# A change to a kernel

A Trainium2 kernel in Tile for eight cores. Each change is traced through the code before it is run; then its result is given, and at the end why.

## The inputs

From the reference program:

~~~python
kernel_name = 'mk_seq_preln_d1_jaxref_r2_58f5d5'
~~~

The reference program's inputs, by name, type and shape, before any split over the cores:

~~~text
L0_attn_hidden_states: bfloat16 [4, 1024, 1024]
L0_attn_Wq: bfloat16 [1024, 1024]
L0_attn_bq: bfloat16 [1024]
L0_attn_Wk: bfloat16 [1024, 1024]
L0_attn_bk: bfloat16 [1024]
L0_attn_Wv: bfloat16 [1024, 1024]
L0_attn_bv: bfloat16 [1024]
L0_ffn_weight: bfloat16 [1024, 1024]
L0_ffn_scale_weight: bfloat16 [1024]
L0_ffn_bias: bfloat16 [1024]
~~~

## The kernel

This version passes the check below.

~~~python
import concourse.bass as bass
from concourse import mybir
from concourse.masks import make_identity
from concourse.kernels.custom_comms.mesh import (
    tile_mesh_allgather_device,
    tile_mesh_alltoall_device,
)
F32 = mybir.dt.float32
BF = mybir.dt.bfloat16
ALU = mybir.AluOpType
ACT = mybir.ActivationFunctionType
AX = mybir.AxisListType
GROUP = [list(range(8))]
HEADS = ("core_b", "hbm")
def input_shard_spec():
    return {
        "L0_attn_hidden_states": ("core_a", None, None),
        "L0_attn_Wq": (None, HEADS),
        "L0_attn_Wk": (None, HEADS),
        "L0_attn_Wv": (None, HEADS),
        "L0_attn_bq": (HEADS,),
        "L0_attn_bk": (HEADS,),
        "L0_attn_bv": (HEADS,),
    }
def kernel(tc, ins, outs):
    nc = tc.nc
    x = ins["L0_attn_hidden_states"]
    out = outs[0]
    P = 128
    with (
        tc.sbuf_pool(name="const", bufs=1) as cp,
        tc.sbuf_pool(name="work", bufs=1) as wp,
        tc.sbuf_pool(name="stream", bufs=3) as sp,
        tc.psum_pool(name="psum", bufs=2) as pp,
    ):
        def ps(tag, shape, dt, bufs):
            return pp.tile(shape, dt, name=tag, tag=tag, bufs=bufs)
        ident = cp.tile([P, P], BF, name="ident")
        make_identity(nc, ident[:])
        blk1 = cp.tile([P, 2, 2, 8], BF, name="blk1")
        nc.vector.memset(blk1[:], 0.0)
        for p in range(2):
            for m in range(2):
                for s in range(2):
                    c = 4 * p + 2 * m + s
                    nc.vector.memset(blk1[64 * s : 64 * s + 64, p, m, c : c + 1], 1.0)
        iota1 = cp.tile([P, 64], BF, name="iota1")
        nc.gpsimd.iota(iota1[:], pattern=[[1, 64]], base=1, channel_multiplier=0,
                       allow_small_or_imprecise_dtypes=True)
        mhalf = cp.tile([P, 8], F32, name="mhalf")
        nc.vector.memset(mhalf[:], -0.5)
        W = {}
        for k in "qkv":
            W[k] = cp.tile([P, 8, 256], BF, name="w" + k)
        def load_w(k):
            nc.scalar.dma_start(out=W[k][:], in_=ins["L0_attn_W" + k].rearrange("(a p) c -> p a c", p=P))
        def load_x(p, t):
            xx = sp.tile([P, 1024], BF, name="xt", tag="xt", bufs=4)
            nc.sync.dma_start(out=xx[:], in_=x[p, t * P : (t + 1) * P, :])
            return xx
        xt0 = [load_x(0, t) for t in range(4)]
        load_w("q")
        brow = cp.tile([P, 2, 2], BF, name="brow")
        with nc.allow_non_contiguous_dma(reason="small bias columns"):
            nc.scalar.dma_start(out=brow[:, 0, :], in_=ins["L0_attn_bq"].rearrange("(m p) -> p m", p=P))
            nc.scalar.dma_start(out=brow[:, 1, :], in_=ins["L0_attn_bk"].rearrange("(m p) -> p m", p=P))
        bcol = cp.tile([P, 2, 2], F32, name="bcol")
        nc.vector.tensor_copy(bcol[:], brow[:])
        load_w("k")
        load_w("v")
        pid = nc.sync.partition_id()
        col0 = (pid % 4) * 256
        bvb = cp.tile([P, 256], BF, name="bvb")
        fbb = cp.tile([P, 1024], BF, name="fbb")
        scl_b = cp.tile([P, 8], BF, name="scl_b")
        scl = cp.tile([P, 8], F32, name="scl")
        def layer_norm(src, dst):
            st = sp.tile([P, 2, 6], F32, name="st")
            for c in range(2):
                nc.vector.bn_stats(st[:, c, :], src[:, c * 512 : (c + 1) * 512])
            mv = sp.tile([P, 2], F32, name="mv")
            nc.vector.bn_aggr(mv[:], st[:])
            rs = sp.tile([P, 1], F32, name="rs")
            nc.gpsimd.tensor_scalar(rs[:], mv[:, 1:2], 1e-5, None, op0=ALU.add)
            rs2 = sp.tile([P, 1], F32, name="rs2")
            nc.gpsimd.tensor_tensor(rs2[:], rs[:], mhalf[:, 0:1], op=ALU.pow)
            nc.vector.tensor_scalar(dst, src, mv[:, 0:1], rs2[:, 0:1], op0=ALU.subtract, op1=ALU.mult)
        def transpose8(src, dst3, eng):
            tp = ps("tp", [P, 8, P], BF, 2)
            for a in range(8):
                nc.tensor.transpose(tp[:, a, :], src[:, a * P : (a + 1) * P], ident[:])
            if eng == 0:
                nc.vector.tensor_copy(dst3, tp[:])
            else:
                nc.scalar.copy(dst3, tp[:])
        pts = [cp.tile([P, 8, 256], BF, name=f"pt{i}") for i in range(2)]
        for t in pts:
            nc.gpsimd.memset(t[64:128, 0, 0:128], 0.0)
            nc.gpsimd.memset(t[0:64, 0, 128:256], 0.0)
        QA = cp.tile([65, 4, 1024], BF, name="QA")
        KA = cp.tile([65, 4, 1024], BF, name="KA")
        nc.gpsimd.memset(KA[64:65, :, :], 1.0)
        VAs = [cp.tile([P, 8, 4, 65], BF, name=f"VA{i}") for i in range(2)]
        for t in VAs:
            nc.gpsimd.memset(t[:, :, :, 64:65], 1.0)
        gblk = [cp.tile([P, P], BF, name=f"gblk{i}") for i in range(2)]
        for t in gblk:
            nc.gpsimd.memset(t[:], 0.0)
        def vkeys(j):
            return slice(j * P - 64, j * P + 64)
        def big(name):
            return sp.tile([P, 8, 1024], BF, name=name, tag="big", bufs=2)
        xnT = [None, None]
        QT = [wp.tile([P, 2, 1024], BF, name=f"QT{i}") for i in range(2)]
        KT = [wp.tile([P, 2, 1024], BF, name=f"KT{i}") for i in range(2)]
        ul = [wp.tile([P, 8, 256], BF, name=f"ul{i}") for i in range(2)]
        q2s = [None, None]
        nmx = [wp.tile([P, 4, 8], BF, name=f"nmx{i}") for i in range(2)]
        def ln_x(p):
            xnT[p] = big(f"xnT{p}")
            for t in range(8):
                xx = xt0[t] if p == 0 and t < 4 else load_x(p, t)
                xn = sp.tile([P, 1024], BF, name="xn", tag="xn", bufs=2)
                layer_norm(xx[:], xn[:])
                transpose8(xn[:], xnT[p][:, :, t * P : (t + 1) * P], 1)
        def proj(p, k, bi, dst):
            for n in range(2):
                for m in range(2):
                    acc = ps("mm", [P, 512], F32, 2)
                    for a in range(8):
                        nc.tensor.matmul(acc[:], W[k][:, a, m * P : (m + 1) * P],
                                         xnT[p][:, a, n * 512 : (n + 1) * 512], start=a == 0, stop=a == 7)
                    d = slice(n * 512, (n + 1) * 512)
                    nc.scalar.activation(dst[:, m, d], acc[:], ACT.Identity, bias=bcol[:, bi, m : m + 1])
                    if k == "q":
                        nc.scalar.activation(q2s[p][:, m, d], acc[:], ACT.Square, bias=bcol[:, bi, m : m + 1])
        def do_q(p):
            q2s[p] = sp.tile([P, 2, 1024], BF, name="q2", tag="t4", bufs=3)
            proj(p, "q", 0, QT[p])
        def qa(p):
            for s in range(2):
                nc.sync.dma_start(out=QA[0:64, s::2, :], in_=QT[p][64 * s : 64 * s + 64, :, :])
        def do_k(p):
            proj(p, "k", 1, KT[p])
        def ka(p):
            for s in range(2):
                nc.sync.dma_start(out=KA[0:64, s::2, :], in_=KT[p][64 * s : 64 * s + 64, :, :])
        def do_v(p):
            for j in range(8):
                acc = ps("mm", [P, 512], F32, 2)
                for a in range(8):
                    if j == 0:
                        for s in range(2):
                            nc.tensor.matmul(acc[64 * s : 64 * s + 64, 0:256], xnT[p][:, a, 960 * s : 960 * s + 64],
                                             W["v"][:, a, :], start=a == 0, stop=a == 7)
                    else:
                        nc.tensor.matmul(acc[:, 0:256], xnT[p][:, a, vkeys(j)], W["v"][:, a, :],
                                         start=a == 0, stop=a == 7)
                nc.scalar.copy(VAs[p][:, j, :, 0:64], acc[:, 0:256].rearrange("p (h d) -> p h d", d=64))
        def pass1(p):
            for m in range(2):
                for i in range(4):
                    accs = [ps("sc", [P, 512], F32, 3) for _ in range(2)]
                    for bb in range(2):
                        b = 2 * i + bb
                        for s in range(2):
                            q = QT[p][64 * s : 64 * s + 64, m, b * P : (b + 1) * P]
                            o = accs[s][:, bb * 256 : (bb + 1) * 256]
                            kk = KT[p][64 * s : 64 * s + 64, m, :]
                            if b == 0:
                                nc.tensor.matmul(o[:, 64:256], q, kk[:, 0:192], start=True, stop=True)
                                nc.tensor.matmul(o[:, 0:64], q, kk[:, 0:64], start=True, stop=True)
                            elif b == 7:
                                nc.tensor.matmul(o[:, 0:192], q, kk[:, 832:1024], start=True, stop=True)
                                nc.tensor.matmul(o[:, 192:256], q, kk[:, 960:1024], start=True, stop=True)
                            else:
                                nc.tensor.matmul(o, q, kk[:, b * P - 64 : b * P + 192], start=True, stop=True)
                    for s in range(2):
                        nc.vector.tensor_reduce(nmx[p][:, 2 * m + s, 2 * i : 2 * i + 2],
                                                accs[s][:].rearrange("p (b k) -> p b k", k=256),
                                                axis=AX.X, op=ALU.max, negate=True)
        def maxrow(p):
            for m in range(2):
                tpm = ps("tp", [P, 8, P], BF, 2)
                nc.tensor.transpose(tpm[0:16, 0, :], nmx[p][:, 2 * m : 2 * m + 2, :].rearrange("p h b -> p (h b)"),
                                    ident[:])
                nmT = sp.tile([16, P], BF, name="nmT", bufs=2)
                nc.vector.tensor_copy(nmT[:], tpm[0:16, 0, :])
                nc.sync.dma_start(out=QA[64:65, 2 * m : 2 * m + 2, :].rearrange("o h (b q) -> o (h b) q", q=P),
                                  in_=nmT[:])
        def pass2(p):
            VA = VAs[p]
            for h in range(4):
                pt = pts[h % 2]
                for i in range(4):
                    acc = ps("sc", [P, 512], F32, 3)
                    for jj in range(2):
                        j = 2 * i + jj
                        o = acc[:, jj * 256 : (jj + 1) * 256]
                        if j == 0:
                            for s in range(2):
                                nc.tensor.matmul(o[64 * s : 64 * s + 64, s * P : (s + 1) * P],
                                                 KA[:, h, 960 * s : 960 * s + 64], QA[:, h, 896 * s : 896 * s + P],
                                                 start=True, stop=True)
                        else:
                            nc.tensor.matmul(o, KA[:, h, vkeys(j)], QA[:, h, (j - 1) * P : (j + 1) * P],
                                             start=True, stop=True)
                    if i == 0:
                        nc.scalar.activation(pt[0:64, 0, 0:128], acc[0:64, 0:128], ACT.Exp, scale=0.125)
                        nc.scalar.activation(pt[64:128, 0, 128:256], acc[64:128, 128:256], ACT.Exp, scale=0.125)
                        nc.scalar.activation(pt[:, 1, :], acc[:, 256:512], ACT.Exp, scale=0.125)
                    else:
                        nc.scalar.activation(pt[:, 2 * i : 2 * i + 2, :].rearrange("p a k -> p (a k)"), acc[:],
                                             ACT.Exp, scale=0.125)
                for i in range(2):
                    pv = ps("pv", [P, 4, 65], F32, 1)
                    for bb in range(4):
                        b = 4 * i + bb
                        nc.tensor.matmul(pv[:, bb, :], pt[:, b, (0 if b == 0 else 128) : (128 if b == 0 else 256)],
                                         VA[:, b, h, :], start=True, stop=False)
                        j = (b + 1) % 8
                        hs = 128 if b == 7 else 0
                        nc.tensor.matmul(pv[:, bb, :], pt[:, j, hs : hs + 128], VA[:, j, h, :], start=False, stop=True)
                    rv = sp.tile([P, 4, 1], F32, name="rv")
                    nc.vector.reciprocal(rv[:], pv[:, :, 64:65])
                    nc.vector.tensor_tensor(ul[p][:, 4 * i : 4 * i + 4, h * 64 : h * 64 + 64], pv[:, :, 0:64],
                                            rv[:].to_broadcast([P, 4, 64]), op=ALU.mult)
        def norms():
            n2 = wp.tile([8, 1024], F32, name="n2")
            for n in range(2):
                acc = ps("mm", [P, 512], F32, 2)
                for p in range(2):
                    for m in range(2):
                        nc.tensor.matmul(acc[0:8, :], blk1[:, p, m, :], q2s[p][:, m, n * 512 : (n + 1) * 512],
                                         start=p == 0 and m == 0, stop=p == 1 and m == 1)
                nc.scalar.copy(n2[:, n * 512 : (n + 1) * 512], acc[0:8, :])
            return n2
        def topk(n2):
            m8 = wp.tile([8, 64], F32, name="m8")
            nw = [sp.tile([8, 1024], F32, name="nw", tag="t4", bufs=3) for i in range(2)]
            src = n2
            for r in range(8):
                nc.vector.max(m8[:, r * 8 : r * 8 + 8], src[:])
                if r < 7:
                    nc.vector.match_replace(nw[r % 2][:], m8[:, r * 8 : r * 8 + 8], src[:], -1.0)
                    src = nw[r % 2]
            mask = nw[0]
            nc.vector.tensor_scalar(mask[:], n2[:], m8[:, 61:62], None, op0=ALU.is_ge)
            nc.vector.memset(mask[:, 0:1], 1.0)
            nc.vector.memset(mask[:, 1023:1024], 1.0)
            rank = nw[1]
            nc.vector.tensor_tensor_scan(rank[:], mask[:], mask[:], 0.0, op0=ALU.add, op1=ALU.max)
            nc.vector.scalar_tensor_tensor(mask[:], rank[:], 64.0, mask[:], op0=ALU.is_le, op1=ALU.mult)
            rk = wp.tile([8, 1024], BF, name="rk")
            nc.vector.tensor_tensor(rk[:], rank[:], mask[:], op=ALU.mult)
            tpr = ps("tp", [P, 8, P], BF, 2)
            for b in range(8):
                nc.tensor.transpose(tpr[:, b, 0:8], rk[:, b * P : (b + 1) * P], ident[0:8, 0:8])
            rkT = wp.tile([P, 2, 8, 4, 1], BF, name="rkT")
            nc.vector.tensor_copy(rkT[:, :, :, :, 0], tpr[:, :, 0:8].rearrange("p b (u h) -> p u b h", h=4))
            nmk = wp.tile([P, 2, 8, 4, 1], BF, name="nmk")
            nc.vector.tensor_scalar(nmk[:], rkT[:], 0.0, None, op0=ALU.is_equal)
            return rkT, nmk
        def onehot(p):
            S = wp.tile([P, 8, 4, 64], BF, name=f"S{p}")
            for b in range(8):
                nc.vector.tensor_tensor(S[:, b], rkT[:, p, b].to_broadcast([P, 4, 64]),
                                        iota1[:].unsqueeze(1).to_broadcast([P, 4, 64]), op=ALU.is_equal)
            return S
        def global_a(p, S):
            gout = []
            for m in range(2):
                tpq = ps("tp", [P, 8, P], BF, 2)
                for b in range(8):
                    nc.tensor.transpose(tpq[:, b, :], QT[p][:, m, b * P : (b + 1) * P], ident[:])
                Qk = sp.tile([P, 8, P], BF, name="Qk", bufs=1)
                nc.scalar.copy(Qk[:], tpq[:])
                tps = ps("tp", [P, 8, P], BF, 2)
                for b in range(8):
                    nc.tensor.transpose(tps[:, b, :], S[:, b, 2 * m : 2 * m + 2, :].rearrange("p h g -> p (h g)"),
                                        ident[:])
                ST = sp.tile([P, 8, P], BF, name="ST", bufs=4)
                nc.scalar.copy(ST[:], tps[:])
                qg = ps("mm", [P, 512], F32, 2)
                for b in range(8):
                    nc.tensor.matmul(qg[:, 0:128], Qk[:, b, :],
                                     S[:, b, 2 * m : 2 * m + 2, :].rearrange("p h g -> p (h g)"),
                                     start=b == 0, stop=b == 7)
                QgT = sp.tile([P, 64], BF, name="QgT", bufs=2)
                for s in range(2):
                    nc.scalar.copy(QgT[64 * s : 64 * s + 64, :], qg[64 * s : 64 * s + 64, 64 * s : 64 * s + 64])
                gm = sp.tile([P, 2], F32, name="gm", bufs=2)
                accs = []
                for n in range(2):
                    acc = ps("sc", [P, 512], F32, 3)
                    accs.append(acc)
                    for s in range(2):
                        hp = slice(64 * s, 64 * s + 64)
                        nc.tensor.matmul(acc[hp, :], QgT[hp, :], KT[p][hp, m, n * 512 : (n + 1) * 512],
                                         start=True, stop=True)
                    nc.vector.tensor_reduce(gm[:, n : n + 1], acc[:], axis=AX.X, op=ALU.max)
                gb = sp.tile([P, 1], F32, name="gb", bufs=2)
                nc.vector.tensor_tensor(gb[:], gm[:, 0:1], gm[:, 1:2], op=ALU.max)
                gn = sp.tile([P, 1], F32, name="gn", bufs=2)
                nc.vector.tensor_scalar(gn[:], gb[:], -0.125, None, op0=ALU.mult)
                Pg = sp.tile([P, 1024], BF, name="Pg", bufs=2)
                gs = sp.tile([P, 2], F32, name="gs", bufs=2)
                for n in range(2):
                    nc.scalar.activation(Pg[:, n * 512 : (n + 1) * 512], accs[n][:], ACT.Exp, bias=gn[:, 0:1],
                                         scale=0.125, accum_out=gs[:, n : n + 1])
                gt = sp.tile([P, 1], F32, name="gt", bufs=2)
                nc.vector.tensor_tensor(gt[:], gs[:, 0:1], gs[:, 1:2], op=ALU.add)
                gr = sp.tile([P, 1], F32, name="gr", bufs=2)
                nc.vector.reciprocal(gr[:], gt[:])
                tpg = ps("tp", [P, 8, P], BF, 2)
                for j in range(8):
                    if j == 0:
                        for s in range(2):
                            nc.tensor.transpose(tpg[64 * s : 64 * s + 64, 0, :], Pg[:, 960 * s : 960 * s + 64], ident[:])
                    else:
                        nc.tensor.transpose(tpg[:, j, :], Pg[:, vkeys(j)], ident[:])
                PgT = sp.tile([P, 8, P], BF, name="PgT", bufs=1)
                nc.vector.tensor_copy(PgT[:], tpg[:])
                gc = ps("mm", [P, 512], F32, 2)
                for j in range(8):
                    nc.tensor.matmul(gc[:, 0:128].rearrange("p (h d) -> p h d", d=64), PgT[:, j, :],
                                     VAs[p][:, j, 2 * m : 2 * m + 2, 0:64], start=j == 0, stop=j == 7)
                gb2 = gblk2[p][m]
                for s in range(2):
                    hp = slice(64 * s, 64 * s + 64)
                    nc.vector.tensor_scalar(gb2[hp, hp], gc[hp, hp], gr[hp, :], None, op0=ALU.mult)
                gout.append((ST, gb2))
            return gout
        gblk2 = [gblk, [cp.tile([P, P], BF, name=f"gblkb{i}") for i in range(2)]]
        for t in gblk2[1]:
            nc.gpsimd.memset(t[:], 0.0)
        def load_xs(p):
            xs = wp.tile([P, 8, 256], BF, name=f"xs{p}")
            nc.sync.dma_start(out=xs[:], in_=x[p].rearrange("(b t) c -> t b c", t=P)[:, :, bass.ds(col0, 256)])
            return xs
        def addb(xs):
            nc.gpsimd.tensor_tensor(xs[:], xs[:], bvb[:].unsqueeze(1).to_broadcast([P, 8, 256]), op=ALU.add)
        def combine(p, xsb, gout):
            ux = ul[p][:].rearrange("p b (h d) -> p b h d", d=64)
            snd = sp.tile([P, 8, 256], BF, name="snd", tag="snd", bufs=1)
            for i in range(2):
                for b in range(4 * i, 4 * i + 4):
                    nc.gpsimd.tensor_tensor(ux[:, b], ux[:, b], nmk[:, p, b].to_broadcast([P, 4, 64]), op=ALU.mult)
                bs = slice(4 * i, 4 * i + 4)
                nc.gpsimd.tensor_tensor(ul[p][:, bs, :], ul[p][:, bs, :], xsb[:, bs, :], op=ALU.add)
                for m in range(2):
                    ST, gb2 = gout[m]
                    sc = ps("mm", [P, 512], F32, 2)
                    for bb in range(4):
                        nc.tensor.matmul(sc[:, bb * P : (bb + 1) * P], ST[:, 4 * i + bb, :], gb2[:],
                                         start=True, stop=True)
                    nc.vector.tensor_tensor(snd[:, bs, m * P : (m + 1) * P],
                                            sc[:].rearrange("p (b f) -> p b f", f=P),
                                            ul[p][:, bs, m * P : (m + 1) * P], op=ALU.add)
            rcv = sp.tile([P, 8, 256], BF, name="rcv", tag="rcv", bufs=1)
            tile_mesh_alltoall_device(tc, rcv[:], snd[:], replica_groups=GROUP)
            return rcv
        def prep_w():
            wT = big("wT")
            for o in range(8):
                wn = sp.tile([P, 1024], BF, name="wn", tag="wn", bufs=2)
                nc.scalar.dma_start(out=wn[:], in_=ins["L0_ffn_weight"][o * P : (o + 1) * P, :])
                nc.gpsimd.tensor_scalar(wn[:], wn[:], scl[:, o : o + 1], 0.0, op0=ALU.mult, op1=ALU.add)
                transpose8(wn[:], wT[:, :, o * P : (o + 1) * P], 1)
            return wT
        def ffn(p, rcv):
            for j in range(2):
                x1 = rcv[:, 4 * j : 4 * j + 4, :].rearrange("p r f -> p (r f)")
                xn2 = sp.tile([P, 1024], BF, name="xn2", bufs=1)
                layer_norm(x1, xn2[:])
                x2T = sp.tile([P, 8, P], BF, name="x2T", bufs=2)
                transpose8(xn2[:], x2T[:], 1)
                x1b = sp.tile([P, 1024], F32, name="x1b", tag="t4", bufs=3)
                nc.gpsimd.tensor_tensor(x1b[:], x1, fbb[:], op=ALU.add)
                ob = sp.tile([P, 1024], BF, name="ob", bufs=2)
                for hf in range(2):
                    acc = ps("mm", [P, 512], F32, 2)
                    hs = slice(hf * 512, (hf + 1) * 512)
                    for a in range(8):
                        nc.tensor.matmul(acc[:], x2T[:, a, :], wT[:, a, hs], start=a == 0, stop=a == 7)
                    nc.vector.tensor_tensor(ob[:, hs], acc[:], x1b[:, hs], op=ALU.add)
                every = big("every")
                tile_mesh_allgather_device(tc, every[:], ob[:], "R P F -> S P R F", replica_groups=GROUP)
                nc.sync.dma_start(out=out[2 * j + p].rearrange("(r t) c -> t r c", t=P), in_=every[:])
        ln_x(0)
        do_q(0)
        qa(0)
        do_k(0)
        ka(0)
        do_v(0)
        with nc.allow_non_contiguous_dma(reason="scale columns"):
            nc.scalar.dma_start(out=scl_b[:], in_=ins["L0_ffn_scale_weight"].rearrange("(a p) -> p a", p=P))
        nc.scalar.dma_start(out=bvb[:], in_=ins["L0_attn_bv"][:].partition_broadcast(P))
        nc.scalar.dma_start(out=fbb[:], in_=ins["L0_ffn_bias"][:].partition_broadcast(P))
        ln_x(1)
        do_q(1)
        n2 = norms()
        pass1(0)
        maxrow(0)
        rkT, nmk = topk(n2)
        do_k(1)
        do_v(1)
        nc.vector.tensor_copy(scl[:], scl_b[:])
        xs = [load_xs(p) for p in range(2)]
        for p in range(2):
            addb(xs[p])
        pass2(0)
        wT = prep_w()
        qa(1)
        ka(1)
        S0 = onehot(0)
        g0 = global_a(0, S0)
        rcv0 = combine(0, xs[0], g0)
        pass1(1)
        maxrow(1)
        S1 = onehot(1)
        g1 = global_a(1, S1)
        ffn(0, rcv0)
        pass2(1)
        rcv1 = combine(1, xs[1], g1)
        ffn(1, rcv1)
~~~

## The check

Each version is built for the chip and then run in the instruction-level simulator with its race detector on. The run must end, and the outputs must be finite and agree with the reference within bounds. A version can fail by a data race, a semaphore race, a deadlock, NaN or inf, wrong values, a read of memory that it has not written, or a refusal by the build. The simulator fills memory that was never written with NaN and refuses most reads of bytes that still belong to an earlier tile. Tile gives a tile its slot at its first write; tiles of one tag take their slots in the order in which the code first writes them, while other ready work may be reordered; a deadlock over slots is found when the kernel is built.

## Change 1, to the kernel above

~~~diff
--- before.py
+++ after.py
@@ -47,8 +47,6 @@
         iota1 = cp.tile([P, 64], BF, name="iota1")
         nc.gpsimd.iota(iota1[:], pattern=[[1, 64]], base=1, channel_multiplier=0,
                        allow_small_or_imprecise_dtypes=True)
-        mhalf = cp.tile([P, 8], F32, name="mhalf")
-        nc.vector.memset(mhalf[:], -0.5)
         W = {}
         for k in "qkv":
             W[k] = cp.tile([P, 8, 256], BF, name="w" + k)
@@ -80,10 +78,8 @@
                 nc.vector.bn_stats(st[:, c, :], src[:, c * 512 : (c + 1) * 512])
             mv = sp.tile([P, 2], F32, name="mv")
             nc.vector.bn_aggr(mv[:], st[:])
-            rs = sp.tile([P, 1], F32, name="rs")
-            nc.gpsimd.tensor_scalar(rs[:], mv[:, 1:2], 1e-5, None, op0=ALU.add)
             rs2 = sp.tile([P, 1], F32, name="rs2")
-            nc.gpsimd.tensor_tensor(rs2[:], rs[:], mhalf[:, 0:1], op=ALU.pow)
+            nc.gpsimd.tensor_scalar(rs2[:], mv[:, 1:2], 1e-5, -0.5, op0=ALU.add, op1=ALU.pow)
             nc.vector.tensor_scalar(dst, src, mv[:, 0:1], rs2[:, 0:1], op0=ALU.subtract, op1=ALU.mult)
         def transpose8(src, dst3, eng):
             tp = ps("tp", [P, 8, P], BF, 2)
@@ -387,40 +383,41 @@
                 every = big("every")
                 tile_mesh_allgather_device(tc, every[:], ob[:], "R P F -> S P R F", replica_groups=GROUP)
                 nc.sync.dma_start(out=out[2 * j + p].rearrange("(r t) c -> t r c", t=P), in_=every[:])
-        ln_x(0)
-        do_q(0)
-        qa(0)
-        do_k(0)
-        ka(0)
-        do_v(0)
-        with nc.allow_non_contiguous_dma(reason="scale columns"):
-            nc.scalar.dma_start(out=scl_b[:], in_=ins["L0_ffn_scale_weight"].rearrange("(a p) -> p a", p=P))
-        nc.scalar.dma_start(out=bvb[:], in_=ins["L0_attn_bv"][:].partition_broadcast(P))
-        nc.scalar.dma_start(out=fbb[:], in_=ins["L0_ffn_bias"][:].partition_broadcast(P))
-        ln_x(1)
-        do_q(1)
-        n2 = norms()
-        pass1(0)
-        maxrow(0)
-        rkT, nmk = topk(n2)
-        do_k(1)
-        do_v(1)
-        nc.vector.tensor_copy(scl[:], scl_b[:])
-        xs = [load_xs(p) for p in range(2)]
-        for p in range(2):
-            addb(xs[p])
-        pass2(0)
-        wT = prep_w()
-        qa(1)
-        ka(1)
-        S0 = onehot(0)
-        g0 = global_a(0, S0)
-        rcv0 = combine(0, xs[0], g0)
-        pass1(1)
-        maxrow(1)
-        S1 = onehot(1)
-        g1 = global_a(1, S1)
-        ffn(0, rcv0)
-        pass2(1)
-        rcv1 = combine(1, xs[1], g1)
-        ffn(1, rcv1)
+        with tc.manual_schedule(engines={mybir.EngineType.Pool, mybir.EngineType.SP}):
+            ln_x(0)
+            do_q(0)
+            qa(0)
+            do_k(0)
+            ka(0)
+            do_v(0)
+            with nc.allow_non_contiguous_dma(reason="scale columns"):
+                nc.scalar.dma_start(out=scl_b[:], in_=ins["L0_ffn_scale_weight"].rearrange("(a p) -> p a", p=P))
+            nc.scalar.dma_start(out=bvb[:], in_=ins["L0_attn_bv"][:].partition_broadcast(P))
+            nc.scalar.dma_start(out=fbb[:], in_=ins["L0_ffn_bias"][:].partition_broadcast(P))
+            ln_x(1)
+            do_q(1)
+            n2 = norms()
+            pass1(0)
+            maxrow(0)
+            rkT, nmk = topk(n2)
+            do_k(1)
+            do_v(1)
+            nc.vector.tensor_copy(scl[:], scl_b[:])
+            xs = [load_xs(p) for p in range(2)]
+            for p in range(2):
+                addb(xs[p])
+            pass2(0)
+            wT = prep_w()
+            qa(1)
+            ka(1)
+            S0 = onehot(0)
+            g0 = global_a(0, S0)
+            rcv0 = combine(0, xs[0], g0)
+            pass1(1)
+            maxrow(1)
+            S1 = onehot(1)
+            g1 = global_a(1, S1)
+            ffn(0, rcv0)
+            pass2(1)
+            rcv1 = combine(1, xs[1], g1)
+            ffn(1, rcv1)
~~~

### Trace

1. The diff, hunk by hunk.
 - Constants: removes `mhalf`, a `[P, 8]` F32 tile of pool `const`, and its Vector memset to -0.5.
 - `layer_norm`: removes tile `rs` and the two gpsimd instructions (`tensor_scalar` add, `tensor_tensor` pow). Adds one gpsimd `tensor_scalar` from `mv[:, 1:2]` into `rs2`, with immediates 1e-5 and -0.5 and ops add, pow.
 - Tail: the same call list, in the same order, is indented under `with tc.manual_schedule(engines={mybir.EngineType.Pool, mybir.EngineType.SP}):`. No tag, shape or index changes.

2. Removed names. Does any line still read `mhalf` or `rs`? `mhalf` was read only in `nc.gpsimd.tensor_tensor(rs2[:], rs[:], mhalf[:, 0:1], op=ALU.pow)`, which goes too. `rs` was read only there. `rv`, `rs2` and `gr` are different names. No orphaned read remains, and space shrinks.

3. The fused instruction. Old value: t = var + 1e-5, then t to the power -0.5. New: op0 add with 1e-5, then op1 pow with -0.5, the tensor on the left both times. For var = 1 both give about 0.999995. The base is positive because variance is at least zero, so the worst case is 1e-5 to the -0.5, about 316, finite. The operand order is right: `tensor_scalar(out, in, s1, s2, op0, op1)` is the form used in `nc.gpsimd.tensor_scalar(wn[:], wn[:], scl[:, o : o + 1], 0.0, op0=ALU.mult, op1=ALU.add)`.

4. Legality of that operand set. Source and destination are SBUF F32 `[P, 1]` tiles; the Trainium skill bars GpSimd from PSUM only, and none is involved. Two immediates replace a tensor operand. Is pow available to GpSimd in a `tensor_scalar`? The removed line ran pow on GpSimd in a `tensor_tensor`, so the ALU operation exists on that engine; the Trainium skill does not say separately for the scalar form. A small doubt remains.

5. Who writes `mv` before the read? `nc.vector.bn_aggr(mv[:], st[:])` precedes on Vector; the tracked dependency crosses to Pool. The Q7 cores lack a barrier between consecutive Pool instructions, but here one instruction replaces a dependent pair and each core reads only its own 16 partitions.

6. Python scope of the last hunk. A `with` block opens no scope, so `rkT`, `nmk`, `wT`, read as closures by `onehot`, `combine` and `ffn`, stay locals of `kernel`. They are bound before the calls: `topk` precedes `onehot(0)`, and `prep_w` precedes `ffn(0, rcv0)`. The nested `allow_non_contiguous_dma` is still around the scale load.

7. What the block does to ordering. By its name and argument it fixes Pool and SP to the order of the code; its implementation is not printed. Data dependencies always point backwards in the code, so they alone cannot form a cycle with program order. Slots can: a cycle would need a tile whose first write comes before, in code order, the last access of the tile whose slot it takes. So each tag used by Pool or SP is tested.

8. Tag `xt`, 4 slots, written by SP. `xt0` takes slots 0-3 before the block. In `ln_x(0)`, t=4 calls `load_x(0, 4)`, needing the slot of `xt0[0]`, whose accesses were all in trip t=0. Trip t=7 needs the slot of t=3. In `ln_x(1)`, t=0 needs that of (0,4). On SP, `qa(0)` and `ka(0)` now stand before `load_x(1, 0)`; they wait for `QT[0]` and `KT[0]`, which need `xnT[0]`, the weights and the biases, the last two loaded on the scalar queue. This costs prefetch but closes no loop.

9. Tag `big`, 2 slots: `xnT0`, `xnT1`, `wT`, then four `every`. `wT` takes the slot of `xnT0`, last read in `do_v(0)`, earlier than `prep_w()`. The first `every` takes that of `xnT1`, last read in `do_v(1)`. `wT` is read up to the last trip of `ffn(1)`, so the second and third `every` pass through one slot; the last may take that one or `wT`'s, both last read earlier. In `ffn(0)`, trip j=1 waits for the output DMA of j=0, which is `nc.sync.dma_start(out=out[2 * j + p]...)`, already earlier on SP. In `ffn(1)`, j=0 waits for the DMA of `ffn(0)`, j=1, again earlier. Closed.

10. Tag `t4`, 3 slots: q2 for p=0, q2 for p=1, `nw[0]`, `nw[1]`, four `x1b`. `nw[0]` takes the third slot at r=0; `nw[1]` at r=1 takes the first q2, last read in `norms()`, earlier. The Pool write of the first `x1b` takes the second q2's slot; the next two take those of `nw[0]` and `nw[1]`, last read in `topk`. The fourth takes the first `x1b`, last read in its own trip of `ffn(0)`. Closed.

11. Single-slot tags. `snd`: the second is written in `combine(1, ...)`, after the first's all-to-all. `rcv`: the second arrives in `combine(1, ...)`, and `ffn(0, rcv0)` stands earlier, so its reads are behind. `ST` has 4 slots for exactly four tiles. `nmT` has 2 and each is consumed in its own trip. `wn` has 2, read by the transposes of the same trip. `ob` has 2 and its third write follows the first's all-gather.

12. Reused fixed tiles. `qa(1)` and `ka(1)` overwrite `QA`/`KA` rows 0-63; the readers are in `pass2(0)`, earlier. `maxrow(0)` writes row 64 before `pass2(0)`, `maxrow(1)` after it and before `pass2(1)`. Does SP stall with `qa(1)` waiting on `pass2(0)`? That needs `maxrow(0)` and `ka(0)`, already earlier on SP. The two `load_xs` also precede. It ends.

13. Pool sequence around the middle. `addb` waits for `xs` (SP, earlier) and `bvb` (scalar queue, earlier). `prep_w` waits for `scl`, copied on Vector before it. `combine(0)` waits for `nmk`, `ul[0]`, `xs[0]`. The `x1b` adds of `ffn(0)` wait for the all-to-all. `combine(1)` Pool work now queues behind `ffn(0)` Pool work, whose inputs need nothing of `combine(1)`. No cycle.

14. Collectives. The helpers' bodies are left out. Could in-order Pool or SP hold a peer's ready signal behind something that needs that peer? All eight cores run the same list: all-to-all 0, two all-gathers, all-to-all 1, two all-gathers. A core's signal for collective n lies behind only earlier work, which needs only collectives before n; by induction each completes, provided the helper issues its signal ahead of its wait. That part is not visible.

15. Do semaphores or races change? Both engines are already strict-order queues in issue; only the chosen order differs, and dependencies are still recorded per tile access. `col0` comes from `pid` on SP before the block, and its one use in `load_xs` is on SP. The Pool memsets of `pts`, `KA`, `VAs` and `gblk` also stand before the block and are tracked against their readers.

16. Weighing. No certain fault appears. The riskiest new constraint is SP order at the `every` slot and the collectives under it; it closes because each output DMA precedes the next `every` in the code and all cores share one order. Residual doubts are a hang through the unseen helper bodies and, less, a refusal of pow in the scalar form. The forecast is a pass.

Verdict before the run: it passes the check (chance of passing: 80 in 100).

### Result

The version was refused by the build.

~~~text
AssertionError: tensor_scalar on nc.gpsimd: op0=add and op1=pow must each be one of bypass, add, subtract, mult, max, min, is_equal, is_gt, is_ge, is_le, is_lt, the Pool engine's TENSOR_SCALAR op set (neuron-cc: NCC_IXCG966 "Instruction engine check failed (Pool)"; a bit-vector op pair is a Vector-engine-only form there, NCC_IBIR766). not_equal and the bit-vector ops run on nc.vector.tensor_scalar; divide, pow, mod and abs_max on neither engine's tensor_scalar
~~~

## Trying a fix

The message refuses a `tensor_scalar` on `nc.gpsimd` with op0=add and op1=pow, because pow is outside the Pool engine's scalar op set; it adds that neither engine's `tensor_scalar` takes pow. The only such line is the one the change put in `layer_norm`, with 1e-5 and -0.5. Step 4 inferred from the old `tensor_tensor` that the op would be available, and left only a small doubt. Moving the line to Vector would not help. The power has to stay in a `tensor_tensor`, whose exponent is a tensor, so `mhalf`, its memset to -0.5 and the intermediate `rs` must return. The other printed gpsimd `tensor_scalar`, in `prep_w`, uses mult and add, both allowed. The manual schedule is not at fault and stays.

~~~diff
--- before.py
+++ after.py
@@ -48,4 +48,6 @@
         nc.gpsimd.iota(iota1[:], pattern=[[1, 64]], base=1, channel_multiplier=0,
                        allow_small_or_imprecise_dtypes=True)
+        mhalf = cp.tile([P, 8], F32, name="mhalf")
+        nc.vector.memset(mhalf[:], -0.5)
         W = {}
         for k in "qkv":
@@ -80,5 +82,7 @@
             nc.vector.bn_aggr(mv[:], st[:])
             rs2 = sp.tile([P, 1], F32, name="rs2")
-            nc.gpsimd.tensor_scalar(rs2[:], mv[:, 1:2], 1e-5, -0.5, op0=ALU.add, op1=ALU.pow)
+            rs = sp.tile([P, 1], F32, name="rs")
+            nc.gpsimd.tensor_scalar(rs[:], mv[:, 1:2], 1e-5, None, op0=ALU.add)
+            nc.gpsimd.tensor_tensor(rs2[:], rs[:], mhalf[:, 0:1], op=ALU.pow)
             nc.vector.tensor_scalar(dst, src, mv[:, 0:1], rs2[:, 0:1], op0=ALU.subtract, op1=ALU.mult)
         def transpose8(src, dst3, eng):
~~~

Both restored Pool instructions are those of the passing kernel, so the refusal should go. `mhalf` and `rs` take the same space as there. In code order on Pool the add stands before the power, and each core reads its own 16 partitions. The remaining risk is the block that fixes Pool and SP order, which the build had not finished testing: a slot cycle or the unprinted collective helpers could still fail. The slot checks closed, so a pass is likely. Chance of passing: 80 in 100.

The patched version passed the check.

The pass confirms that the refusal is gone and `tc.manual_schedule` stays; this version was not run on a chip. The patch cures the fault but gives up the fusion in `layer_norm`. Two claims are too strong: "the intermediate `rs` must return", since the add could write back into `mv[:, 1:2]`, and "has to stay in a `tensor_tensor`", since ScalarE's square root with Vector's reciprocal is another route to the power. No other printed line needs mending.

## Why change 1 failed

The form of the instruction decides, not the engine alone: each op of a Pool `tensor_scalar` must belong to the set of that form, and an op accepted in a Pool `tensor_tensor` may be outside it. The rule comes from the message. Before the change, the lines were protected because the power ran in the `tensor_tensor` and the scalar form did only the add. `ln_x(0)` builds the first fused instruction, before any simulation.

On a chip. The build refuses this version, so no program exists and nothing reaches a chip.

The trace in hindsight. Step 4 went wrong. From "The removed line ran pow on GpSimd in a `tensor_tensor`, so the ALU operation exists on that engine" it kept only "a small doubt" about `tensor_scalar`, without a check that one op set serves both forms.

The printed code held a hint, not a proof: the old `layer_norm` spent a `[P, 8]` constant, `mhalf`, and two instructions on what one scalar form would do, while the other Pool `tensor_scalar`, in `prep_w`, uses only mult and add. The op set itself is stated by the message.

Step 16 ranked a hang in the collectives above this refusal; the order should have been reversed, since no printed line runs pow in a `tensor_scalar`, while the slot checks of steps 8 to 11 had closed. Step 7's concern with `tc.manual_schedule` produced no fault: the patched version keeps it and passes. Step 7 also promised that each tag used by Pool or SP is tested, yet steps 8 to 11 leave out `mv` and `rs2`, which Pool reads and writes; no fault came of that.

To carry over. When a change puts an op into a Pool `tensor_scalar`, check it against that instruction form's own op set: pow is accepted in the Pool `tensor_tensor` here and refused in the `tensor_scalar` of Pool and of Vector.
